# A change to a kernel

A Trainium2 kernel in raw Bass. Each change is traced through the code before it is run; then its result is given, and at the end why.

## The inputs

From the reference program:

~~~python
kernel_name = 'mk_xattn_ffn_d2_seqx_r8_77e9d5'
~~~

The reference program's inputs, by name, type and shape:

~~~text
x: float32 [4, 256, 256]
itok_BxS_13_99985: int32 [4, 256]
ctx_2048: float32 [4, 256, 256]
L0_ffn_weight: bfloat16 [256, 256]
L1_xattn_Wq: float32 [256, 256]
L1_xattn_bq: float32 [256]
L1_xattn_Wkv: float32 [256, 512]
L1_xattn_bkv: float32 [512]
L1_xattn_Wp: float32 [256, 256]
L1_xattn_bp: float32 [256]
L1_ffn_weight: float32 [256, 256]
L1_ffn_bias: float32 [256]
~~~

## The kernel

This version passes the check below. Parts that the changes do not touch are left out, as marked.

~~~python
from contextlib import ExitStack
import concourse.bass as bass
from concourse import mybir
P = 128
F32 = mybir.dt.float32
BF16 = mybir.dt.bfloat16
I16 = mybir.dt.int16
I32 = mybir.dt.int32
F16 = mybir.dt.float16
U8 = mybir.dt.uint8
ALU = mybir.AluOpType
ACT = mybir.ActivationFunctionType
AX = mybir.AxisListType
EPS = 1e-5
ROUND = 1.5 * 2.0 ** 23
E4M3_MAX = 448.0
E4M3_MIN_NORMAL = 2.0 ** -6
E4M3_ROUND = 1.5 * 2.0 ** 20
E4M3_SHIFT = 2.0 ** 20
LN255 = 5.541263545158426
VOCAB = 12500
FIRST_MAINS = 3
QT_BANK = 5
KEY_PARTS = (4, 6)
NORM_AT = 4
PARTS = 3
PAIRS = 4
PT = 4
UNPACK_LAG = 6
WEIGH_LAG = 7
FILLERS = 4
BIAS_AT = 9
HALF_UNIT = 2.0 ** 24
DIVIDE_AT = 9
TURN_AT = 9
COPY_AT = 10
PROJECT_AT = 11
ADD_AT = 15
UNITS = ((0, 1), (2, 3), (4, 5), (6,), (7,))
ROOTS = ((0, 2), (2, 4), (4, 7), (7, 8))
BY_ACT = 2
def build(nc, x, tok, ctx_in, w8, wq, bq, wkv, bkv, wp, bp, wt, bt, scratch, out):
    T = x.shape[0] * x.shape[1]
    D = x.shape[2]
    NT = T // P
    NK = ctx_in.shape[0] * ctx_in.shape[1]
    KT = NK // P
    E = ctx_in.shape[0]
    C = D // P
    H = 16
    HD = D // H
    NP = H // 2
    PER = VOCAB // E
    SCALE = 1.0 / HD ** 0.5
    assert (T, D, NK, E) == (1024, 256, 1024, 4)
    x_v = x.rearrange("b s d -> (b s) d").rearrange("(p t) d -> p t d", t=NT)
# ... lines 57 to 60 left out
    with ExitStack() as st:
        def sb(name, shape, dt=F32):
            return st.enter_context(nc.sbuf_tensor(name, shape, dt))
        def sem(name):
            return st.enter_context(nc.semaphore(name))
        xs = sb("xs", [P, NT, D])
        hs = sb("hs", [P, NT, D])
        tokens = sb("tokens", [P, NT], I32)
# ... lines 69 to 96 left out
        bq_b = sb("bq_b", [P, D])
        bp_b = sb("bp_b", [P, D])
        bt_b = sb("bt_b", [P, D])
        identf = sb("identf", [P, P])
        identb = sb("identb", [P, P], BF16)
        onesf = sb("onesf", [P, P])
# ... lines 103 to 151 left out
        G = 2
        NG = NT // G
# ... lines 154 to 168 left out
        PW = NK + NK // 2
# ... lines 170 to 179 left out
        ps = st.enter_context(nc.psum_tensor("ps", [P, 8, 512], F32))
        TRB = [4, 5]
        KVB = [6, 7, 2, 3]
        NS = 3
        PV_BANKS = [6, 7]
        ld_ctx = [sem("ld_ctx0"), sem("ld_ctx1")]
        ld_x, ld_tok, ld_wkv, ld_bkv = sem("ld_x"), sem("ld_tok"), sem("ld_wkv"), sem("ld_bkv")
        ld_w8, ld_wt, ld_wq, ld_wp, ld_b = sem("ld_w8"), sem("ld_wt"), sem("ld_wq"), sem("ld_wp"), sem("ld_b")
        scattered, ld_sorted, ld_order = sem("scattered"), sem("ld_sorted"), sem("ld_order")
        stored = sem("stored")
# ... lines 190 to 204 left out
        y_full, y_added = sem("y_full"), sem("y_added")
        kround, kd_ready, krest1 = sem("kround"), sem("kd_ready"), sem("krest1")
        khi, kmid, klo = sem("khi"), sem("kmid"), sem("klo")
        keys_zeroed = sem("keys_zeroed")
        keys_turned = [sem(f"keys_turned{r}") for r in range(KT)]
        vmax_ready, vdiag_ready, vn_ready, vals_ready = sem("vmax_ready"), sem("vdiag_ready"), sem("vn_ready"), sem("vals_ready")
        scaled_wp = sem("scaled_wp")
        hmax_ready, hinv_ready, hdiv_ready, fe_ready = sem("hmax_ready"), sem("hinv_ready"), sem("hdiv_ready"), sem("fe_ready")
        sab_ready, zeros_ready, nmr3_ready, qdiv_ready = sem("sab_ready"), sem("zeros_ready"), sem("nmr3_ready"), sem("qdiv_ready")
        h8_ready, h8T_full, h8T_ready = sem("h8_ready"), sem("h8T_full"), sem("h8T_ready")
        o8_full, o8_ready, x2_ready = sem("o8_full"), sem("o8_ready"), sem("x2_ready")
        h3T_full, h3T_ready, q_full, qraw_ready = sem("h3T_full"), sem("h3T_ready"), sem("q_full"), sem("qraw_ready")
        qinv_ready, qint_ready, qcopy_ready = sem("qinv_ready"), sem("qint_ready"), sem("qcopy_ready")
        qT_full, qT_by_act = sem("qT_full"), sem("qT_by_act")
        q_turned = [sem(f"q_turned{t}") for t in range(NT)]
        s_full, max_ready, scaled_max, bias_ready = sem("s_full"), sem("max_ready"), sem("scaled_max"), sem("bias_ready")
        exp_done, unpacked, pv_done = sem("exp_done"), sem("unpacked"), sem("pv_done")
        turned = [sem(f"turned{i}") for i in range(PAIRS)]
        linv_ready, att_ready, x3b_ready = sem("linv_ready"), sem("att_ready"), sem("x3b_ready")
        attT_full, attT_ready, proj_full, x3_ready = sem("attT_full"), sem("attT_ready"), sem("proj_full"), sem("x3_ready")
        unpacked_last = sem("unpacked_last")
        h4T_full, h4T_ready, tern_full, x4_ready = sem("h4T_full"), sem("h4T_ready"), sem("tern_full"), sem("x4_ready")
        def pair_turned(eng, t, w):
            eng.wait_ge(turned[w % PAIRS], t * (16 * (NP // PAIRS)) + 16 * (w // PAIRS + 1))
        def prob_of(w):
            return (prob_low if w % PAIRS < 2 else prob_high)[:, w % 2, :]
        def before(t, u, d=1):
            return (t, u - d) if u >= d else (t - 1, u - d + H)
        def count(t, u):
            return t * H + (u + 1)
        def first_tile(t):
            return t == 0
        def score_buffer(k, u):
            return (k * H + u) % NS
        def score_banks(k, u):
            first = 2 * score_buffer(k, u)
            return ps[:, first:first + 2, :].rearrange("p a n -> p (a n)")
        def tiles(engine, body):
            for t in range(NT):
                body(t, t % NS)
        job_list = [("main", t) for t in range(FIRST_MAINS)] + [("extra", e) for e in range(1, E)]
        job_list += [("main", t) for t in range(FIRST_MAINS, NT)]
        JOBS = len(job_list)
        def sums_step(t):
            return FIRST_MAINS + E + 1 + t // 2 if t <= FIRST_MAINS else t + E + 1
        def tiles_at(step):
            return [t for t in range(NT) if sums_step(t) == step]
        TURN_BANKS = [4, 5, 2, 3, 4]
        PRODUCT_BANKS = [0, 1, 0, 1, 5]
        block = st.enter_context(nc.Block())
        @block.sync
        def _(sp):
            for g in range(2):
                sp.dma_start(ctx[:, 4 * g:4 * g + 4, :], ctx_v[:, 4 * g:4 * g + 4, :]).then_inc(ld_ctx[g], 16)
            sp.dma_start(wkv_s[:, :, :], wkv.rearrange("(c p) n -> p c n", p=P)).then_inc(ld_wkv, 16)
            sp.dma_start(w8_s[:, :, :], w8.rearrange("(c p) n -> p c n", p=P)).then_inc(ld_w8, 16)
            sp.dma_start(wt_s[:, :, :], wt.rearrange("(c p) n -> p c n", p=P)).then_inc(ld_wt, 16)
            sp.dma_start(wq_s[:, :, :], wq.rearrange("(c p) n -> p c n", p=P)).then_inc(ld_wq, 16)
            sp.dma_start(wp_s[:, :, :], wp.rearrange("(c p) n -> p c n", p=P)).then_inc(ld_wp, 16)
            for b_s, b in ((bq_b, bq), (bp_b, bp), (bt_b, bt)):
                sp.dma_start(b_s[:, :], b.partition_broadcast(P)).then_inc(ld_b, 16)
            sp.wait_ge(scattered, 16 * NT)
            sp.dma_start(xs[:, :, :], sorted_v[:, :, 0:D]).then_inc(ld_sorted, 16)
            sp.dma_start(token_of[:, :].unsqueeze(2), sorted_v[:, :, D:D + 1].bitcast(I32),
                         allow_slow_non_contiguous=True).then_inc(ld_order, 16)
            sp.wait_ge(consts, 6)
            sp.wait_ge(klo, 1)
            for r in range(KT):
                for a in range(2):
                    sp.dma_start_transpose(keysT[:, a, :, r * P:(r + 1) * P],
                                           ksplit[:, r * H:(r + 1) * H, :, :].rearrange("p a s d -> p (a s d)")).then_inc(
                                               keys_turned[r], 16)
            sp.wait_ge(zeros_ready, 1)
            for i in range(2):
                for r in range(i * KT // 2, (i + 1) * KT // 2):
                    sp.wait_ge(keys_turned[r], 32)
                for a in range(2):
                    other = slice(P // 2, P) if a == 0 else slice(0, P // 2)
                    sp.dma_start(keysT[other, a, :, i * NK // 2:(i + 1) * NK // 2],
                                 zeros[other, :].unsqueeze(1).broadcast_to([P // 2, NP, NK // 2])).then_inc(keys_zeroed, 16)
            def attention(t, k):
                for w in range(NP):
                    sp.wait_ge(exp_done, count(t, 2 * w + 1))
                    if not (first_tile(t) and w < PAIRS):
                        sp.wait_ge(pv_done, count(*before(t, 2 * w + 1, 2 * PAIRS)))
                    else:
                        for i in range(max(1, w * PW // NK), (w * PW + PW - 1) // NK + 1):
                            sp.wait_ge(q_turned[i], 16)
                    sp.dma_start_transpose(rawT[:, w % PAIRS, :, :], prob_of(w)).then_inc(turned[w % PAIRS], 16)
            sp.wait_ge(vals_ready, 1)
            for t in range(1, NT):
                sp.wait_ge(qint_ready, (1, 3)[t // (NT // 2)])
                sp.wait_ge(qcopy_ready, (2, 3)[t // (NT // 2)])
                sp.dma_start_transpose(qT[:, t, :, :], qint[:, t, :, :].rearrange("p h x -> p (h x)")).then_inc(q_turned[t], 16)
            sp.wait_ge(qT_full, 1)
            tiles(sp, attention)
        @block.gpsimd
        def _(pool):
            n = [0]
            def step(ins):
                n[0] += 1
                ins.then_inc(pool_done, 1)
                pool.wait_ge(pool_done, n[0])
            g = nc.gpsimd
            g.memset(identf[:, :], 0.0).then_inc(consts, 1)
            g.memset(identb[:, :], 0.0).then_inc(consts, 1)
            g.memset(onesf[:, :], 1.0).then_inc(consts, 1)
            g.memset(half[:, :], -0.5).then_inc(consts, 1)
            g.memset(zeros[:, :].bitcast(F32), 0.0).then_inc(zeros_ready, 1)
# ... lines 314 to 330 left out
            def inverse_root(lo, hi, signal=None):
                step(g.tensor_scalar(vareps[:, lo:hi], mv[:, lo:hi, 1], EPS, None, ALU.add))
                root = g.tensor_tensor(rstd[:, lo:hi], vareps[:, lo:hi], half[:, 0:hi - lo], ALU.pow)
                if signal is None:
                    step(root)
                else:
                    root.then_inc(signal, 1)
# ... lines 338 to 365 left out
            for k in range(2):
                part = slice(k * NT // 2, (k + 1) * NT // 2)
                pool.wait_ge(qdiv_ready, k + 1)
                g.tensor_scalar(qscale[:, part, :], qdiv[:, part, :], SCALE, None, ALU.mult).then_inc(qinv_ready, 1)
            def exp_bias(t, u):
                pool.wait_ge(max_ready, count(t, u))
                if not (first_tile(t) and u < 4):
                    pool.wait_ge(exp_done, count(*before(t, u, 4)))
                slot = slice(u % 4, u % 4 + 1)
                g.tensor_scalar(ebias[:, slot], nmax[:, slot], qscale[:, t, u:u + 1], LN255,
                                ALU.mult, ALU.add).then_inc(bias_ready, 1)
            def unpack(t, u):
                w, half_of = u // 2, u % 2
                if half_of == 0:
                    pair_turned(pool, t, w)
                    if not (first_tile(t) and u < 2 * PT):
                        pool.wait_ge(pv_done, count(*before(t, u, 2 * PT)))
                part = slice(half_of * KT // 4, (half_of + 1) * KT // 4)
                g.tensor_copy(byteT[:, w % PT, part, :, :],
                              rawT[:, w % PAIRS, part, :].bitcast(U8).rearrange(
                                  "p b (q j) -> p b j q", j=2)).then_inc(unpacked, 1)
            def attention(t, k):
                for u in range(H):
                    exp_bias(t, u)
                    if not (first_tile(t) and u < UNPACK_LAG):
                        unpack(*before(t, u, UNPACK_LAG))
                    if u in (BIAS_AT, BIAS_AT + 1):
                        part = slice((u - BIAS_AT) * P, (u - BIAS_AT + 1) * P)
                        g.tensor_tensor(xs[:, t, part], xs[:, t, part], bp_b[:, part], ALU.add).then_inc(x3b_ready, 1)
            pool.wait_ge(ld_b, 48)
            pool.wait_ge(h3_ready, NT)
            pool.wait_ge(qinv_ready, 2)
            tiles(pool, attention)
            def fourth_root(i):
                pool.wait_ge(sums4_ready, ROOTS[i][1])
                inverse_root(*ROOTS[i], rstd4)
            def scatter_output(i):
                pool.wait_ge(x4_ready, i + 1)
                for t in UNITS[i]:
                    g.indirect_dma_start(out_rows, bass.IndirectOffsetOnAxis(ap=token_of[:, t:t + 1], axis=0),
                                         x4[:, t, :], None).then_inc(stored, 16)
            fourth_root(0)
            for u in range(H - UNPACK_LAG, H - 2 * BY_ACT):
                unpack(NT - 1, u)
            fourth_root(1)
            fourth_root(2)
            pool.wait_ge(ld_order, 16)
            scatter_output(0)
            scatter_output(1)
            fourth_root(3)
            for i in range(2, len(UNITS)):
                scatter_output(i)
            pool.wait_ge(stored, 16 * NT)
        @block.scalar
        def _(act):
# ... lines 421 to 426 left out
            for g in range(2):
                act.wait_ge(ctxT_full, 2 * g + 2)
                a.copy(ctxT[:, 1, 512 * g:512 * g + 512], ps[:, 2 * g + 1, :]).then_inc(ctxT_by_act, 1)
            def copy_hT(j):
                act.wait_ge(hT_full, j + 1)
                if j >= 2:
                    act.wait_ge(z_full, j - 1)
                a.copy(hT[:, j % 2, 0:C, :], ps[:, TRB[0], 0:D].rearrange("p (c q) -> p c q", c=C)).then_inc(hT_ready, 1)
            def copy_guT(j):
                act.wait_ge(guT_full, j + 1)
                if j >= 2:
                    act.wait_ge(y_full, j - 1)
                a.copy(guT[:, j % 2, :, :], ps[:, TRB[1], 0:D].rearrange("p (c q) -> p c q", c=C)).then_inc(guT_ready, 1)
            def second_norm(t):
                act.wait_ge(rstd2, t + 1)
                a.activation(hs[:, t, :], xs[:, t, :], ACT.Identity, bias=nmr[:, t:t + 1],
                             scale=rstd[:, t:t + 1]).then_inc(h2_ready, 1)
            def key_parts(s):
                k3 = krest[:, :, :, :].rearrange("p r h d -> p (r h) d")
                for i, (need, done) in enumerate(((kd_ready, khi), (krest1, kmid))):
                    if s - KEY_PARTS[i] in (0, 1):
                        rows = slice((s - KEY_PARTS[i]) * KT * H // 2, (s - KEY_PARTS[i] + 1) * KT * H // 2)
                        act.wait_ge(need, 1)
                        a.copy(ksplit[:, rows, i, :], k3[:, rows, :]).then_inc(done, 1)
            copy_hT(0)
            for s in range(JOBS + 3):
# ... lines 453 to 470 left out
            def copy_h8(g):
                act.wait_ge(h8T_full, g + 1)
                if g >= 2:
                    act.wait_ge(o8_full, g - 1)
                a.copy(h8T[:, g % 2, :, :].rearrange("p c q -> p (c q)"),
                       ps[:, 6 + g % 2, :].bitcast(BF16)[:, 0:G * D]).then_inc(h8T_ready, 1)
            def scale_o8(g):
                act.wait_ge(o8_full, g + 1)
                if g >= 2:
                    act.wait_ge(x2_ready, g - 1)
                else:
                    act.wait_ge(sab_ready, 1)
                a.activation(o8[:, g % 2, :], ps[:, g % 2, :], ACT.Copy, scale=sab[:, 0:1]).then_inc(o8_ready, 1)
# ... lines 484 to 488 left out
            def copy_group(g, full, dst, bank, free_after, signal):
                act.wait_ge(full, g + 1)
                if g >= 2:
                    act.wait_ge(free_after, g - 1)
                a.copy(dst[:, g % 2, :, :].rearrange("p c q -> p (c q)"), ps[:, bank, :]).then_inc(signal, 1)
            def third_norm(k):
                act.wait_ge(nmr3_ready, k + 1)
                for t in range(k * NT // 2, (k + 1) * NT // 2):
                    a.activation(hs[:, t, :], xs[:, t, :], ACT.Identity, bias=nmr[:, t:t + 1],
                                 scale=rstd[:, t:t + 1]).then_inc(h3_ready, 1)
            third_norm(0)
# ... lines 500 to 504 left out
            for k in range(2):
                rows = slice(k * NT // 2 * H, (k + 1) * NT // 2 * H)
                act.wait_ge(qint_ready, 1 + k)
                for i in range(1 + k, PARTS):
                    a.copy(ksplit[:, rows, i, :], ksplit[:, rows, 0, :]).then_inc(qcopy_ready, 1)
                if k == 0:
                    act.wait_ge(qT_full, 1)
                    a.copy(qT[:, 0, :, :].rearrange("p j q -> p (j q)"), ps[:, QT_BANK, :].bitcast(BF16)).then_inc(qT_by_act, 1)
            def head_exp(t, k, u):
                w = u // 2
                act.wait_ge(bias_ready, count(t, u))
                if u % 2 == 0 and not (first_tile(t) and w < PAIRS):
                    pair_turned(act, *((t, w - PAIRS) if w >= PAIRS else (t - 1, w - PAIRS + NP)))
                if u % 2 == 0:
                    probs = prob_of(w)[:, 0:NK // 2].bitcast(U8).rearrange("p (b q j) -> p b q j", q=P, j=2)
                    s_in = score_banks(k, u).rearrange("p (b j q) -> p b q j", j=2, q=P)
                else:
                    probs, s_in = prob_of(w)[:, NK // 2:PW], score_banks(k, u)
                a.activation(probs, s_in, ACT.Exp,
                             bias=ebias[:, u % 4:u % 4 + 1], scale=qscale[:, t, u:u + 1],
                             accum_out=lsum[:, t, u:u + 1]).then_inc(exp_done, 1)
            def copy_att(t):
                act.wait_ge(attT_full, t + 1)
                if t >= 2:
                    act.wait_ge(proj_full, t - 1)
                a.copy(attT[:, t % 2, :, :].rearrange("p c q -> p (c q)"),
                       ps[:, PV_BANKS[t % 2], 0:D]).then_inc(attT_ready, 1)
            def attention(t, k):
                for u in range(H):
                    head_exp(t, k, u)
                    if u == COPY_AT and not first_tile(t):
                        copy_att(t - 1)
            tiles(act, attention)
            def copy_h4(i):
                act.wait_ge(h4T_full, i + 1)
                if i >= 2:
                    act.wait_ge(tern_full, i - 1)
                n4 = len(UNITS[i]) * C
                a.copy(hT[:, i % 2, 0:n4, :].rearrange("p c q -> p (c q)"),
                       ps[:, TURN_BANKS[i], 0:n4 * P]).then_inc(h4T_ready, 1)
            def unpack_last(w):
                pair_turned(act, NT - 1, w)
                act.wait_ge(pv_done, count(NT - 1, 2 * w - 2 * PT))
                a.copy(byteT[:, w % PT, :, :, :],
                       rawT[:, w % PAIRS, 0:KT // 2, :].bitcast(U8).rearrange("p b (q j) -> p b j q", j=2)).then_inc(unpacked_last, 1)
            unpack_last(NP - 2)
            copy_h4(0)
            unpack_last(NP - 1)
            copy_h4(1)
            copy_att(NT - 1)
            for i in range(2, len(UNITS)):
                copy_h4(i)
        @block.vector
        def _(dve):
            v = nc.vector
            n = [0]
            def step(ins):
                n[0] += 1
                ins.then_inc(dve_done, 1)
                dve.wait_ge(dve_done, n[0])
            dve.wait_ge(ld_tok, 16)
            for e in range(1, E):
                last = v.tensor_scalar(ge[:, e - 1, :], tokens[:, :], float(PER * e), None, ALU.is_ge)
            step(last)
            v.tensor_scalar(mask[:, 0, :], ge[:, 0, :], -1.0, 1.0, ALU.mult, ALU.add)
            for e in range(1, E - 1):
                v.tensor_tensor(mask[:, e, :], ge[:, e - 1, :], ge[:, e, :], ALU.subtract)
            v.tensor_copy(mask[:, E - 1, :], ge[:, E - 2, :]).then_inc(mask_ready, 1)
            dve.wait_ge(colsum_full, 1)
            v.tensor_copy(colsum[:, :], ps[0:E * NT, 4, 0:P]).then_inc(colsum_ready, 1)
            dve.wait_ge(ranks_full, 1)
            step(v.tensor_tensor(ranks[:, :, :], ps[:, 5, 0:E * NT].rearrange("p (e t) -> p e t", e=E), mask[:, :, :],
                                 ALU.mult))
            step(v.tensor_reduce(dest_f[:, :], ranks[:, :, :].rearrange("p e t -> p t e"), AX.X, ALU.add))
            v.tensor_copy(dest[:, :], dest_f[:, :]).then_inc(dest_ready, 1)
            step(v.tensor_copy(starts[:, :], ps[:, 5, E * NT:E * NT + E]))
            dve.wait_ge(rowid_ready, 4)
            step(v.tensor_scalar(expert[:, :, :], rowid[:, :, :], starts[:, 1:2], None, ALU.is_ge))
            for e in range(2, E):
                step(v.scalar_tensor_tensor(expert[:, :, :], rowid[:, :, :], starts[:, e:e + 1], expert[:, :, :],
                                            ALU.is_ge, ALU.add))
            v.tensor_tensor(is_main[:, :], expert[:, 0, :], expert[:, 1, :], ALU.is_equal)
            v.tensor_copy(tile_expert[:, :], expert[:, 1, :])
# ... lines 588 to 599 left out
            def wide_wait():
                wide_uses[0] += 1
                dve.wait_ge(wide_full, wide_uses[0])
            def wide_free(ins):
                ins.then_inc(wide_used, 1)
                dve.wait_ge(wide_used, wide_uses[0])
            def fp8_round(t, e, q, signal):
                step(v.tensor_scalar(e.bitcast(I32), t.bitcast(I32), 0x7F800000, None, ALU.bitwise_and))
                step(v.tensor_scalar(e, e, E4M3_MIN_NORMAL, E4M3_ROUND, ALU.max, ALU.mult))
                step(v.tensor_tensor(t, t, e, ALU.add))
                v.tensor_tensor(q, t, e, ALU.subtract).then_inc(signal, 1)
            def weights(r):
                if r == 0:
                    dve.wait_ge(ld_w8, 16)
                    v.tensor_reduce(wamax[:, :], w8_s[:, :, :], AX.XY, ALU.max,
                                    apply_absolute_value=True).then_inc(w_ready, 1)
                if r == 1:
                    wide_wait()
# ... lines 618 to 629 left out
            def first_norm_sums():
                dve.wait_ge(ld_sorted, 16)
                for t in range(NT):
                    v.bn_stats(stats[:, t, :], xs[:, t, :]).then_inc(dve_done, 1)
                n[0] += NT
                dve.wait_ge(dve_done, n[0])
                for t in range(NT):
                    last = v.bn_aggr(mv[:, t, :], stats[:, t, :])
                last.then_inc(sums1_ready, 1)
            dve.wait_ge(ld_bkv, 16)
            for r in range(KT):
                dve.wait_ge(kv_full, r + 1)
                v.tensor_tensor(kv[:, r, :], ps[:, KVB[r % 4], :], bkv_b[:, :], ALU.add).then_inc(kv_ready, 1)
                if r == NORM_AT:
                    first_norm_sums()
# ... lines 645 to 651 left out
            def background(s):
# ... lines 653 to 656 left out
                if s in (1, 2):
# ... lines 658 to 660 left out
                    k2 = kq[:, part, :, :].rearrange("p r h d -> p (r h d)")
                    v.tensor_scalar(k2, k2, ROUND, ROUND, ALU.add, ALU.subtract).then_inc(kround, 1)
                if s in (3, 4):
                    c = s - 3
                    v.tensor_reduce(vmax[:, c * P:(c + 1) * P], kv[:, :, D + c * P:D + (c + 1) * P].rearrange("p r c -> p c r"),
                                    AX.X, ALU.max, apply_absolute_value=True).then_inc(vmax_ready, 1)
                if s == 6:
                    wide_wait()
# ... lines 669 to 698 left out
            def largest_h(t):
                dve.wait_ge(h2_ready, t + 1)
                v.tensor_reduce(hmax[:, t:t + 1], hs[:, t, :], AX.X, ALU.max,
                                apply_absolute_value=True).then_inc(hmax_ready, 1)
            def gate(j):
                z = ps[:, j % 2, 0:D]
                dve.wait_ge(sig_ready, j + 1)
                step(v.tensor_tensor(zz[:, j % 2, :], z, sig[:, j % 2, :], ALU.mult))
                if j >= 2:
                    dve.wait_ge(guT_full, j - 1)
                v.tensor_tensor(gu[:, j % 2, :], z, zz[:, j % 2, :], ALU.mult).then_inc(gu_ready, 1)
            def add_expert(j):
                y = ps[:, 2 + j % 2, 0:D]
                dve.wait_ge(y_full, j + 1)
                kind, which = job_list[j]
                if kind == "extra":
                    dve.wait_ge(extra_ready, 2 * which)
                    row, rows_mask = xs[:, first_tiles[which - 1], :], extra_mask[:, which - 1:which]
                else:
                    row, rows_mask = xs[:, which, :], is_main[:, which:which + 1]
                v.scalar_tensor_tensor(row, y, rows_mask, row, ALU.mult, ALU.add).then_inc(y_added, 1)
                dve.wait_ge(y_added, j + 1)
            def second_sums(t):
                step(v.bn_stats(stats[:, t, :], xs[:, t, :]))
                v.bn_aggr(mv[:, t, :], stats[:, t, :]).then_inc(sums2_ready, 1)
# ... lines 724 to 746 left out
            def tokens_of(a, g):
                return a[:, G * g:G * g + G, :].rearrange("p t d -> p (t d)")
            def take_exponent(g):
                dve.wait_ge(fe_ready, g + 1)
                e = fe[:, g, :].bitcast(I32)
                v.tensor_scalar(e, e, 0x7F800000, 0x00400000, ALU.bitwise_and, ALU.bitwise_or).then_inc(dve_done, 1)
                n[0] += 1
            def add_unit(g):
                dve.wait_ge(hdiv_ready, g + 1)
                v.scalar_tensor_tensor(tokens_of(hs, g), fe[:, g, :], E4M3_MIN_NORMAL * E4M3_ROUND, tokens_of(hs, g),
                                       ALU.max, ALU.add).then_inc(dve_done, 1)
                n[0] += 1
            def subtract_unit(g):
                if g >= 2:
                    dve.wait_ge(h8T_full, g - 1)
                v.scalar_tensor_tensor(h8[:, g % 2, :], fe[:, g, :], E4M3_MIN_NORMAL * E4M3_ROUND, tokens_of(hs, g),
                                       ALU.max, ALU.subtract).then_inc(h8_ready, 1)
# ... lines 764 to 774 left out
            def norm_tiles(lo, hi, signal):
                for t in range(lo, hi):
                    v.tensor_scalar(hs[:, t, :], xs[:, t, :], mv[:, t, 0:1], rstd[:, t:t + 1],
                                    ALU.subtract, ALU.mult).then_inc(signal, 1)
            def group_sums(g):
                for t in range(G * g, G * g + G):
                    v.bn_stats(stats[:, t, :], xs[:, t, :]).then_inc(dve_done, 1)
                n[0] += G
                dve.wait_ge(dve_done, n[0])
                for t in range(G * g, G * g + G):
                    last = v.bn_aggr(mv[:, t, :], stats[:, t, :])
                return last
            def negative_means(k):
                part = slice(k * NT // 2, (k + 1) * NT // 2)
                dve.wait_ge(rstd3, k + 1)
                v.scalar_tensor_tensor(nmr[:, part], mv[:, part, 0], -1.0, rstd[:, part],
                                       ALU.mult, ALU.mult).then_inc(nmr3_ready, 1)
            for g in range(NG):
                dve.wait_ge(o8_ready, g + 1)
                v.tensor_tensor(tokens_of(xs, g), tokens_of(xs, g), o8[:, g % 2, :], ALU.add).then_inc(x2_ready, 1)
                dve.wait_ge(x2_ready, g + 1)
                last = group_sums(g)
# ... lines 797 to 801 left out
            dve.wait_ge(vn_ready, 1)
            v.tensor_scalar(vals[:, :, :], vq[:, :, :], ROUND, ROUND, ALU.add, ALU.subtract).then_inc(vals_ready, 1)
            def head_max(t, k, u):
                dve.wait_ge(s_full, count(t, u))
                if not (first_tile(t) and u < 4):
                    dve.wait_ge(bias_ready, count(*before(t, u, 4)))
                v.tensor_reduce(nmax[:, u % 4:u % 4 + 1], score_banks(k, u), AX.X, ALU.max,
                                negate=True).then_inc(max_ready, 1)
            dve.wait_ge(ld_b, 48)
            bq_g = bq_b[:, :].unsqueeze(1).broadcast_to([P, G, D])
            for k in range(2):
                for g in range(k * NG // 2, (k + 1) * NG // 2):
                    dve.wait_ge(q_full, g + 1)
                    v.tensor_tensor(qraw[:, G * g:G * g + G, :, :].rearrange("p t h d -> p t (h d)"),
                                    ps[:, 4 + g, :].rearrange("p (t d) -> p t d", d=D), bq_g,
                                    ALU.add).then_inc(qraw_ready, 1)
                dve.wait_ge(qraw_ready, (k + 1) * NG // 2)
                h2 = NT // 2
                part = slice(k * h2, (k + 1) * h2)
                step(v.tensor_reduce(qmax[:, part, :], qraw[:, part, :, :], AX.X, ALU.max, apply_absolute_value=True))
                v.tensor_scalar(qdiv[:, part, :], qmax[:, part, :], 1.0 / 127.0, 1e-8 / SCALE, ALU.mult, ALU.max).then_inc(qdiv_ready, 1)
                dve.wait_ge(qdiv_ready, k + 1)
                step(v.reciprocal(qinv[:, part, :], qdiv[:, part, :]))
                step(v.tensor_tensor(qraw[:, part, :, :], qraw[:, part, :, :],
                                     qinv[:, part, :].unsqueeze(3).broadcast_to([P, h2, H, HD]), ALU.mult))
                if k == 0:
                    for r in range(KT):
                        dve.wait_ge(keys_turned[r], 32)
                for i in range(1 + k):
                    v.tensor_scalar(ksplit[:, k * h2 * H:(k + 1) * h2 * H, i, :],
                                    qraw[:, part, :, :].rearrange("p t h d -> p (t h) d"), ROUND, ROUND,
                                    ALU.add, ALU.subtract).then_inc(qint_ready, 1)
            def invert_sums(t):
                dve.wait_ge(exp_done, count(t, H - 1))
                v.reciprocal(linv[:, :], lsum[:, t, :]).then_inc(linv_ready, 1)
            def add_projection(t):
                dve.wait_ge(proj_full, t + 1)
                dve.wait_ge(x3b_ready, 2 * t + 2)
                v.tensor_tensor(xs[:, t, :], ps[:, PV_BANKS[t % 2], D:2 * D], xs[:, t, :], ALU.add).then_inc(x3_ready, 1)
            def divide(t, k):
                dve.wait_ge(linv_ready, t + 1)
                dve.wait_ge(pv_done, count(t, H - 1))
                v.tensor_tensor(att[:, t, :].rearrange("p (h d) -> p h d", d=HD),
                                ps[:, PV_BANKS[t % 2], 0:D].rearrange("p (h d) -> p h d", d=HD),
                                linv[:, :].unsqueeze(2).broadcast_to([P, H, HD]), ALU.mult).then_inc(att_ready, 1)
            def attention(t, k):
                for u in range(H):
                    head_max(t, k, u)
                    if u == 1 and not first_tile(t):
                        invert_sums(t - 1)
                    if u == DIVIDE_AT and not first_tile(t):
                        divide(t - 1, k - 1)
                    if u == ADD_AT and not first_tile(t):
                        add_projection(t - 1)
            tiles(dve, attention)
            def unit(a, i):
                return a[:, UNITS[i][0]:UNITS[i][-1] + 1, :].rearrange("p t d -> p (t d)")
            def fourth_sums(lo, hi):
                for t in range(lo, hi):
                    v.bn_stats(stats[:, t, :], xs[:, t, :]).then_inc(dve_done, 1)
                n[0] += hi - lo
                dve.wait_ge(dve_done, n[0])
                for t in range(lo, hi):
                    v.bn_aggr(mv[:, t, :], stats[:, t, :]).then_inc(sums4_ready, 1)
            def fourth_norm(i):
                dve.wait_ge(rstd4, [k for k, (lo, hi) in enumerate(ROOTS) if lo <= UNITS[i][0] < hi][0] + 1)
                norm_tiles(UNITS[i][0], UNITS[i][-1] + 1, h4_ready)
            def output_base(i):
                step(v.tensor_tensor(x4[:, UNITS[i][0]:UNITS[i][-1] + 1, :], xs[:, UNITS[i][0]:UNITS[i][-1] + 1, :],
                                     bt_b[:, :].unsqueeze(1).broadcast_to([P, len(UNITS[i]), D]), ALU.add))
            def add_ternary(i):
                dve.wait_ge(tern_full, i + 1)
                v.tensor_tensor(unit(x4, i), ps[:, PRODUCT_BANKS[i], 0:len(UNITS[i]) * D], unit(x4, i), ALU.add).then_inc(x4_ready, 1)
            last_tile = NT - 1
            dve.wait_ge(x3_ready, NT - 1)
            fourth_sums(0, 2)
            fourth_sums(2, 4)
            fourth_norm(0)
            fourth_sums(4, 7)
            invert_sums(last_tile)
            fourth_norm(1)
            output_base(0)
            output_base(1)
            add_ternary(0)
            fourth_norm(2)
            divide(last_tile, last_tile)
            add_ternary(1)
            output_base(2)
            fourth_norm(3)
            add_projection(last_tile)
            dve.wait_ge(x3_ready, NT)
            fourth_sums(last_tile, NT)
            output_base(3)
            add_ternary(2)
            fourth_norm(4)
            output_base(4)
            for i in range(3, len(UNITS)):
                add_ternary(i)
        @block.tensor
        def _(pe):
            m = nc.tensor
            pe.wait_ge(idents, 3)
            def keep_warm(n, bank):
                for i in range(n):
                    m.transpose(ps[:, bank, :].bitcast(BF16)[:, i % 8 * P:(i % 8 + 1) * P], identb[:, :], identb[:, :])
            pe.wait_ge(mask_ready, 1)
            masks = mask[:, :, :].rearrange("p e t -> p (e t)")
            pairs = E * NT
            m.matmul(ps[0:pairs, 4, 0:P], masks, onesf[:, :], start=True, stop=True).then_inc(colsum_full, 1)
            m.matmul(ps[:, 5, 0:pairs], tri[:, :], masks, start=True, stop=False)
            pe.wait_ge(colsum_ready, 1)
            m.matmul(ps[:, 5, 0:pairs], colsum[:, :], tri[0:pairs, 0:pairs], start=False, stop=True)
            m.matmul(ps[:, 5, pairs:pairs + E], colsum[:, :], tri[0:pairs, 0:pairs:NT], start=True,
                     stop=True).then_inc(ranks_full, 1)
            for g in range(2):
                pe.wait_ge(ld_ctx[g], 16)
                for c in range(C):
                    for r in range(4):
                        last = m.transpose(ps[:, 2 * g + c, r * P:(r + 1) * P], ctx[:, 4 * g + r, c * P:(c + 1) * P],
                                           identf[:, :])
                    last.then_inc(ctxT_full, 1)
            def weights(r):
                wide = ps[:, 5, :]
                if r == 1:
                    pe.wait_ge(w_ready, 1)
                    pe.wait_ge(sched_ready, 1)
                    m.transpose(wide[0:1, 0:P], wamax[:, 0:1], identf[:, :]).then_inc(wide_full, 1)
                if r == 2:
                    pe.wait_ge(w_ready, 2)
                    pe.wait_ge(wide_used, 1)
                    m.matmul(wide[:, 0:1], onesf[0:1, :], w1[:, 1:2], start=True, stop=True).then_inc(wide_full, 1)
                if r == KT - 1:
                    pe.wait_ge(w_ready, 3)
# ... lines 935 to 964 left out
            def expert_product(j, bank, lhs, full):
                kind, which = job_list[j]
                e = which if kind == "extra" else tile_experts[which]
                for c in range(C):
                    last = m.matmul(ps[:, bank, 0:D], lhs[:, c, :], ctxT_e[:, c, e, :], start=(c == 0), stop=(c == C - 1))
                last.then_inc(full, 1)
# ... lines 971 to 990 left out
            def expert_gu(j):
                pe.wait_ge(gu_ready, j + 1)
                if j >= 1:
                    pe.wait_ge(guT_ready, j)
                else:
                    pe.wait_ge(wide_used, 3)
                for c in range(C):
                    last = m.transpose(ps[:, TRB[1], c * P:(c + 1) * P], gu[:, j % 2, c * P:(c + 1) * P], identf[:, :])
                last.then_inc(guT_full, 1)
# ... lines 1000 to 1026 left out
            pe.wait_ge(wide_used, 6)
            m.transpose(ps[0:1, 7, 0:P], hmax1[:, 0:1], identf[:, :]).then_inc(wide_full, 1)
            pe.wait_ge(hmax_ready, NT + 2)
            pe.wait_ge(wide_used, 7)
            m.matmul(ps[:, 7, 0:2], onesf[0:1, :], h1[:, 1:3], start=True, stop=True).then_inc(wide_full, 1)
            pe.wait_ge(sab_ready, 1)
            for g in range(3):
# ... lines 1034 to 1036 left out
            def h8_turn(g):
                pe.wait_ge(h8_ready, g + 1)
                if g >= 2:
                    pe.wait_ge(h8T_ready, g - 1)
                h8t = ps[:, 6 + g % 2, :].bitcast(BF16)
                for c in range(G * C):
                    last = m.transpose(h8t[:, c * P:(c + 1) * P], h8[:, g % 2, c * P:(c + 1) * P], identb[:, :])
                last.then_inc(h8T_full, 1)
            def h8_product(g):
                pe.wait_ge(h8T_ready, g + 1)
                if g >= 2:
                    pe.wait_ge(o8_ready, g - 1)
                for i in range(G):
                    for c in range(C):
                        last = m.matmul(ps[:, g % 2, i * D:(i + 1) * D], h8T[:, g % 2, i * C + c, :], w8T[:, c, :],
                                        start=(c == 0), stop=(c == C - 1))
                last.then_inc(o8_full, 1)
# ... lines 1054 to 1063 left out
            def turn_group(g, src, bank, need, full):
                pe.wait_ge(need, G * g + G)
                for t in range(G * g, G * g + G):
                    for c in range(C):
                        k = (t % G) * C + c
                        last = m.transpose(ps[:, bank, k * P:(k + 1) * P], src[:, t, c * P:(c + 1) * P], identf[:, :])
                last.then_inc(full, 1)
            def product_group(g, lhs, w, bank, need, full):
                pe.wait_ge(need, g + 1)
                for i in range(G):
                    for c in range(C):
                        last = m.matmul(ps[:, bank, i * D:(i + 1) * D], lhs[:, g % 2, i * C + c, :], w[:, c, :],
                                        start=(c == 0), stop=(c == C - 1))
                last.then_inc(full, 1)
# ... lines 1078 to 1082 left out
            def scores(t, k, u):
                if not (first_tile(t) and u < NS):
                    pe.wait_ge(exp_done, count(*before(t, u, NS)))
                if u == 0 and not first_tile(t):
                    pe.wait_ge(q_turned[t], 16)
                bank = 2 * score_buffer(k, u)
                for b in range(2):
                    last = m.matmul(ps[:, bank + b, :], qT[:, t, u // 2, :], keysT[:, u % 2, u // 2, 512 * b:512 * b + 512],
                                    start=True, stop=True)
                last.then_inc(s_full, 1)
            keep_warm(8, 3)
# ... lines 1094 to 1100 left out
            keep_warm(8, 3)
            def weigh(t, k, u, fillers=True):
                if t == NT - 1 and u % 2 == 0 and u >= H - 2 * BY_ACT:
                    pe.wait_ge(unpacked_last, u // 2 - NP + BY_ACT + 1)
                elif u % 2 == 0:
                    pe.wait_ge(unpacked, t * H + u + 2)
                else:
                    pair_turned(pe, t, u // 2)
                if u == 0 and t >= 2:
                    pe.wait_ge(x3_ready, t - 1)
                if fillers:
                    idle = ps[:, PV_BANKS[t % 2], D:2 * D].bitcast(BF16)
                    for i in range(FILLERS):
                        m.transpose(idle[:, i * P:(i + 1) * P], identb[:, :], identb[:, :])
                out = ps[:, PV_BANKS[t % 2], u * HD:(u + 1) * HD]
                for r in range(KT):
                    if u % 2 == 0:
                        probT = byteT[:, (u // 2) % PT, r // 2, r % 2, :]
                    else:
                        probT = rawT[:, (u // 2) % PAIRS, KT // 2 + r, :]
                    last = m.matmul(out, probT.bitcast(F16), vals[:, r, u * HD:(u + 1) * HD],
                                    start=(r == 0), stop=(r == KT - 1))
                last.then_inc(pv_done, 1)
            def att_turn(t):
                pe.wait_ge(att_ready, t + 1)
                for c in range(C):
                    last = m.transpose(ps[:, PV_BANKS[t % 2], c * P:(c + 1) * P], att[:, t, c * P:(c + 1) * P], identf[:, :])
                last.then_inc(attT_full, 1)
            def project(t, c):
                if c == 0:
                    pe.wait_ge(attT_ready, t + 1)
                    pe.wait_ge(scaled_wp, 1)
                last = m.matmul(ps[:, PV_BANKS[t % 2], D:2 * D], attT[:, t % 2, c, :], wp_s[:, c, :],
                                start=(c == 0), stop=(c == C - 1))
                if c == C - 1:
                    last.then_inc(proj_full, 1)
            def attention(t, k):
                final = t == NT - 1
                for u in range(H):
                    if u + NS < H:
                        scores(t, k, u + NS)
                    elif not final:
                        scores(t + 1, k + 1, u + NS - H)
                    if u in (TURN_AT, PROJECT_AT, PROJECT_AT + 1) and not first_tile(t):
                        if u == TURN_AT:
                            att_turn(t - 1)
                        else:
                            project(t - 1, u - PROJECT_AT)
                        weigh(t, k, u - WEIGH_LAG, fillers=False)
                    elif u >= WEIGH_LAG:
                        weigh(t, k, u - WEIGH_LAG)
                    elif not first_tile(t):
                        weigh(t - 1, k - 1, u - WEIGH_LAG + H)
            def h4_turn(i):
                pe.wait_ge(h4_ready, UNITS[i][-1] + 1)
                if i == 4:
                    pe.wait_ge(h4T_ready, 1)
                k4 = 0
                for t in UNITS[i]:
                    for c in range(C):
                        last = m.transpose(ps[:, TURN_BANKS[i], k4 * P:(k4 + 1) * P], hs[:, t, c * P:(c + 1) * P], identf[:, :])
                        k4 += 1
                last.then_inc(h4T_full, 1)
            def ternary(i):
                pe.wait_ge(h4T_ready, i + 1)
                if i in (2, 3):
                    pe.wait_ge(x4_ready, i - 1)
                for k4 in range(len(UNITS[i])):
                    for c in range(C):
                        last = m.matmul(ps[:, PRODUCT_BANKS[i], k4 * D:(k4 + 1) * D], hT[:, i % 2, k4 * C + c, :], wtT[:, c, :],
                                        start=(c == 0), stop=(c == C - 1))
                last.then_inc(tern_full, 1)
            pe.wait_ge(vals_ready, 1)
            pe.wait_ge(keys_zeroed, 4 * 16)
            pe.wait_ge(qT_by_act, 1)
            for u in range(NS):
                scores(0, 0, u)
            pe.wait_ge(qraw_ready, NG)
            tiles(pe, attention)
            def late_weigh(u):
                weigh(NT - 1, NT - 1, u)
            late_weigh(9)
            pe.wait_ge(exp_done, NT * H)
            keep_warm(8, TURN_BANKS[3])
            h4_turn(0)
            late_weigh(10)
            late_weigh(11)
            ternary(0)
            late_weigh(12)
            late_weigh(13)
            h4_turn(1)
            ternary(1)
            late_weigh(14)
            late_weigh(15)
            att_turn(NT - 1)
            h4_turn(2)
            project(NT - 1, 0)
            project(NT - 1, 1)
            ternary(2)
            h4_turn(3)
            ternary(3)
            keep_warm(8, TURN_BANKS[3])
            h4_turn(4)
            ternary(4)
_NAMES = ["x", "itok_BxS_13_99985", "ctx_2048", "L0_ffn_weight", "L1_xattn_Wq", "L1_xattn_bq", "L1_xattn_Wkv",
          "L1_xattn_bkv", "L1_xattn_Wp", "L1_xattn_bp", "L1_ffn_weight", "L1_ffn_bias"]
def kernel(**inputs):
    import numpy as np
    import concourse.bacc as bacc
    from concourse.bass_utils import run_bass_kernel_spmd
    nc = bacc.Bacc("TRN2", target_bir_lowering=False, num_devices=1)
    arrays, args = {}, []
    for name in _NAMES:
        a = np.ascontiguousarray(inputs[name])
        arrays[f"in_{name}"] = a
        args.append(nc.dram_tensor(f"in_{name}", a.shape, mybir.dt.from_np(a.dtype), kind="ExternalInput").ap())
    shape = inputs["x"].shape
    out = nc.dram_tensor("out_0", shape, mybir.dt.float32, kind="ExternalOutput").ap()
    scratch = nc.dram_tensor("scratch", (shape[0] * shape[1], shape[2] + 1), mybir.dt.float32, kind="Internal").ap()
# ... lines 1220 to 1223 left out
~~~

## The check

Each version is built for the chip and then run in the instruction-level simulator with its race detector on. The run must end, and the outputs must be finite and agree with the reference within bounds. A version can fail by a data race, a semaphore race, a deadlock, NaN or inf, wrong values, a read of memory that it has not written, or a refusal by the build. The simulator fills memory that was never written with NaN and refuses most reads of bytes that still belong to an earlier tile.

## Change 1, to the kernel above

~~~diff
--- before.py
+++ after.py
@@ -29,13 +29,13 @@
 UNPACK_LAG = 6
 WEIGH_LAG = 7
 FILLERS = 4
-BIAS_AT = 9
 HALF_UNIT = 2.0 ** 24
 DIVIDE_AT = 9
 TURN_AT = 9
 COPY_AT = 10
-PROJECT_AT = 11
-ADD_AT = 15
+PROJECT_AT = 12
+RESIDUAL_AT = 11
+MOVE_AT = 15
 UNITS = ((0, 1), (2, 3), (4, 5), (6,), (7,))
 ROOTS = ((0, 2), (2, 4), (4, 7), (7, 8))
 BY_ACT = 2
@@ -220,7 +220,7 @@
         s_full, max_ready, scaled_max, bias_ready = sem("s_full"), sem("max_ready"), sem("scaled_max"), sem("bias_ready")
         exp_done, unpacked, pv_done = sem("exp_done"), sem("unpacked"), sem("pv_done")
         turned = [sem(f"turned{i}") for i in range(PAIRS)]
-        linv_ready, att_ready, x3b_ready = sem("linv_ready"), sem("att_ready"), sem("x3b_ready")
+        linv_ready, att_ready = sem("linv_ready"), sem("att_ready")
         attT_full, attT_ready, proj_full, x3_ready = sem("attT_full"), sem("attT_ready"), sem("proj_full"), sem("x3_ready")
         unpacked_last = sem("unpacked_last")
         h4T_full, h4T_ready, tern_full, x4_ready = sem("h4T_full"), sem("h4T_ready"), sem("tern_full"), sem("x4_ready")
@@ -389,9 +389,6 @@
                     exp_bias(t, u)
                     if not (first_tile(t) and u < UNPACK_LAG):
                         unpack(*before(t, u, UNPACK_LAG))
-                    if u in (BIAS_AT, BIAS_AT + 1):
-                        part = slice((u - BIAS_AT) * P, (u - BIAS_AT + 1) * P)
-                        g.tensor_tensor(xs[:, t, part], xs[:, t, part], bp_b[:, part], ALU.add).then_inc(x3b_ready, 1)
             pool.wait_ge(ld_b, 48)
             pool.wait_ge(h3_ready, NT)
             pool.wait_ge(qinv_ready, 2)
@@ -529,11 +526,16 @@
                     act.wait_ge(proj_full, t - 1)
                 a.copy(attT[:, t % 2, :, :].rearrange("p c q -> p (c q)"),
                        ps[:, PV_BANKS[t % 2], 0:D]).then_inc(attT_ready, 1)
+            def move_sum(t):
+                act.wait_ge(proj_full, t + 1)
+                a.copy(xs[:, t, :], ps[:, PV_BANKS[t % 2], D:2 * D]).then_inc(x3_ready, 1)
             def attention(t, k):
                 for u in range(H):
                     head_exp(t, k, u)
                     if u == COPY_AT and not first_tile(t):
                         copy_att(t - 1)
+                    if u == MOVE_AT and not first_tile(t):
+                        move_sum(t - 1)
             tiles(act, attention)
             def copy_h4(i):
                 act.wait_ge(h4T_full, i + 1)
@@ -552,7 +554,9 @@
             unpack_last(NP - 1)
             copy_h4(1)
             copy_att(NT - 1)
-            for i in range(2, len(UNITS)):
+            copy_h4(2)
+            move_sum(NT - 1)
+            for i in range(3, len(UNITS)):
                 copy_h4(i)
         @block.vector
         def _(dve):
@@ -834,10 +838,6 @@
             def invert_sums(t):
                 dve.wait_ge(exp_done, count(t, H - 1))
                 v.reciprocal(linv[:, :], lsum[:, t, :]).then_inc(linv_ready, 1)
-            def add_projection(t):
-                dve.wait_ge(proj_full, t + 1)
-                dve.wait_ge(x3b_ready, 2 * t + 2)
-                v.tensor_tensor(xs[:, t, :], ps[:, PV_BANKS[t % 2], D:2 * D], xs[:, t, :], ALU.add).then_inc(x3_ready, 1)
             def divide(t, k):
                 dve.wait_ge(linv_ready, t + 1)
                 dve.wait_ge(pv_done, count(t, H - 1))
@@ -851,8 +851,6 @@
                         invert_sums(t - 1)
                     if u == DIVIDE_AT and not first_tile(t):
                         divide(t - 1, k - 1)
-                    if u == ADD_AT and not first_tile(t):
-                        add_projection(t - 1)
             tiles(dve, attention)
             def unit(a, i):
                 return a[:, UNITS[i][0]:UNITS[i][-1] + 1, :].rearrange("p t d -> p (t d)")
@@ -888,7 +886,6 @@
             add_ternary(1)
             output_base(2)
             fourth_norm(3)
-            add_projection(last_tile)
             dve.wait_ge(x3_ready, NT)
             fourth_sums(last_tile, NT)
             output_base(3)
@@ -1126,12 +1123,17 @@
                 for c in range(C):
                     last = m.transpose(ps[:, PV_BANKS[t % 2], c * P:(c + 1) * P], att[:, t, c * P:(c + 1) * P], identf[:, :])
                 last.then_inc(attT_full, 1)
+            def residual(t):
+                pe.wait_ge(attT_ready, t + 1)
+                total = ps[:, PV_BANKS[t % 2], D:2 * D]
+                m.matmul(total, identf[:, :], xs[:, t, :], start=True, stop=False)
+                m.matmul(total, onesf[0:1, :], bp_b[0:1, :], start=False, stop=False)
             def project(t, c):
                 if c == 0:
                     pe.wait_ge(attT_ready, t + 1)
                     pe.wait_ge(scaled_wp, 1)
                 last = m.matmul(ps[:, PV_BANKS[t % 2], D:2 * D], attT[:, t % 2, c, :], wp_s[:, c, :],
-                                start=(c == 0), stop=(c == C - 1))
+                                start=False, stop=(c == C - 1))
                 if c == C - 1:
                     last.then_inc(proj_full, 1)
             def attention(t, k):
@@ -1141,9 +1143,11 @@
                         scores(t, k, u + NS)
                     elif not final:
                         scores(t + 1, k + 1, u + NS - H)
-                    if u in (TURN_AT, PROJECT_AT, PROJECT_AT + 1) and not first_tile(t):
+                    if u in (TURN_AT, RESIDUAL_AT, PROJECT_AT, PROJECT_AT + 1) and not first_tile(t):
                         if u == TURN_AT:
                             att_turn(t - 1)
+                        elif u == RESIDUAL_AT:
+                            residual(t - 1)
                         else:
                             project(t - 1, u - PROJECT_AT)
                         weigh(t, k, u - WEIGH_LAG, fillers=False)
@@ -1171,6 +1175,7 @@
                                         start=(c == 0), stop=(c == C - 1))
                 last.then_inc(tern_full, 1)
             pe.wait_ge(vals_ready, 1)
+            pe.wait_ge(ld_b, 48)
             pe.wait_ge(keys_zeroed, 4 * 16)
             pe.wait_ge(qT_by_act, 1)
             for u in range(NS):
@@ -1194,6 +1199,7 @@
             late_weigh(15)
             att_turn(NT - 1)
             h4_turn(2)
+            residual(NT - 1)
             project(NT - 1, 0)
             project(NT - 1, 1)
             ternary(2)
~~~

### Trace

1. The hunks in order.
 - Constants: `BIAS_AT` and `ADD_AT` go; `PROJECT_AT` becomes 12; `RESIDUAL_AT` = 11 and `MOVE_AT` = 15 appear.
 - Semaphore `x3b_ready` goes.
 - Pool loses the in-place bias add on `xs[:, t, part]`.
 - Scalar gains `move_sum`: PSUM bank `PV_BANKS[t % 2]`, columns 256:512, into `xs[:, t, :]`, incrementing `x3_ready`. It is called at u = 15 and in the tail.
 - Vector loses `add_projection` in the loop and the tail.
 - Tensor gains `residual`, two matmuls into columns 256:512; `project` never starts a group; a `ld_b` wait is added; the tail gets `residual(NT - 1)`.

2. Names. The printed users of `x3b_ready`, `BIAS_AT` and `ADD_AT` are all removed in the diff: the pool loop, `add_projection` and the vector loop. No printed line keeps a dead name.

3. Operands of `residual`. The first matmul has `identf` [128,128] as stationary and `xs[:, t, :]` [128,256] as moving, both F32, giving identity.T @ xs = xs. The second has `onesf[0:1, :]` [1,128] and `bp_b[0:1, :]` [1,256], K = 1, so every output row receives the bias. The output is 256 fp32 columns, 1024 bytes in one bank. `weights` already multiplies by `onesf[0:1, :]`, and a group of K = 128 followed by K = 32 is already accumulated in bank 5. In `move_sum`, ACT reads PSUM and writes F32 SBUF, which the engine table permits.

4. Does the accumulation group survive from `residual` to the last `project`? In tile t = 1: u = 9 runs `att_turn(0)` in bank 6, u = 11 `residual(0)`, u = 12 `project(0, 0)`, u = 13 `project(0, 1)`. Between them run `weigh(1, 4)` and `weigh(1, 5)`, whose `start=(r == 0)` falls in bank 7, and scores in banks 0 to 5. The Trainium skill's PSUM page says a `first_mm` clears the bits of its whole bank on the written quadrants and leaves data alone. No other start touches bank 6 in that interval. `residual` starts with `start=True`, sets bits on columns 256:512, and three `start=False` matmuls add to them. Earlier filler transposes in those columns are overwritten. The sum is xs + bp + att·wp, as before, with another rounding order.

5. Does that start damage columns 0:256? `residual` first waits `attT_ready >= t + 1`, so `copy_att(t)` has finished reading them, and it follows `att_turn`, which waited for `att_ready` after `divide`. No later reader of those columns exists for the tile, and bank access against ACT is ordered.

6. Is `xs` complete when PE reads it? The last writer in the printed lines is the vector add with `x2_ready`, on which the vector engine itself waits for each g before `group_sums`. Later it increments `qraw_ready`, and PE waits `qraw_ready >= NG` before `tiles(pe, attention)`. That order carries to every `residual`. The Pool writer is gone, so no other engine changes xs in the loop.

7. Is `bp_b` loaded? Three DMAs each add 16 to `ld_b`; PE waits for 48, the full total, so no partial completion can satisfy it. `onesf` and `identf` are already covered by `idents` and earlier uses.

8. Can `move_sum` overwrite `xs[:, t, :]` while something reads it? It waits `proj_full >= t + 1`; that increment is on the last project matmul, behind `residual` on PE. The tensor page states that matmuls complete in program order, so the read is done. The third norm's reads by ACT and the statistics reads by vector precede `h3_ready` and `nmr3_ready`, which feed the query work that PE already waited for. This closes.

9. Bank reuse after the move. `weigh(t, ..., 0)` for t >= 2 waits `x3_ready >= t - 1`. For t = 2 it needs 1, which `move_sum(0)` gives at the end of tile 1; for t = 7 it needs 6, met once tiles 0 to 5 are moved. `x3_ready` has one increment per tile, only from ACT, reaching 7 in the loop and 8 in the tail. No different increments compete.

10. Removed vector waits. `add_projection` also waited for `proj_full`. Could `invert_sums(t)` now overwrite `linv` under `divide(t - 1)`? `divide(0)` raises `att_ready`; PE waits for it at u = 9 of tile 1, then issues the scores of tile 2 at u = 13. Vector takes `head_max(2, 0)` after `s_full` for them, before `invert_sums(1)` at u = 1. In the tail, the `x3_ready >= 7` wait covers `divide(6)`. The order remains.

11. Loop deadlock. ACT at u = 10 waits in `copy_att(t - 1)` for `att_turn` at PE u = 9; PE there needs only exp through u = 9 for `scores(t, 12)`. At PE u = 11, `scores(t, 14)` needs exp 11, issued after the copy. At ACT u = 15, `move_sum` needs PE u = 13, whose `scores(t + 1, 0)` needs exp 13, already issued; `weigh(t, 4)` and `weigh(t, 5)` before it need unpacking and transposes of pair 2, depending on exps up to 8. No cycle forms.

12. Tail. ACT runs `copy_h4(1)`, `copy_att(7)`, `copy_h4(2)`, `move_sum(7)`. PE runs `att_turn(7)`, `h4_turn(2)`, `residual(7)`, two projects, `ternary(2)`. `copy_h4(2)` needs `h4T_full` 3 and `tern_full` 1, both ahead of `residual`; `h4_turn(2)` needs `h4_ready` 6 from `fourth_norm(2)`, before vector's `divide(7)`. `move_sum(7)` needs `proj_full` 8, which precedes `ternary(2)`. Vector then passes `x3_ready >= 8` and computes the last statistics; `fourth_norm(3)` for tile 6 already precedes that wait, so `h4_turn(3)` is served. `copy_h4(3)` needs `tern_full` 2, long past. The tail progresses.

13. Weighing. The riskiest access is the three-part accumulation in a bank shared with attention output; it is closed by the `attT_ready` wait and by `weigh` of the neighbouring tile using the other bank. The rewritten `xs` is closed by `proj_full`. Left-out lines, including the scaling of `wp_s`, are not altered. No fault is found, so the forecast is a pass.

Verdict before the run: it passes the check (chance of passing: 88 in 100).

### Result

The version passed the check. It also gave the right result on a Trainium2 chip.

## Why change 1 passed

A near version failed with a data race:

~~~text
PsumBankConflict: PSUM bank conflict (core 0): PE WRITE(ps) and the earlier Activation READ(ps) both use PSUM bank 6, partitions 0-31, and nothing orders them: the earlier instruction is Activation instruction #112 and engine PE is only synchronized with Activation instructions through #111.
Prior Instruction I-1429 : ACT TensorCopy wait:S[attT_full]>=1 out=[dt.float32@attT_set:[[512, 128], [1, 256]]] in=[dt.float32@ps_set+3072:[[4096, 128], [1, 256]]]  update:S[attT_ready]++1
[cut]
~~~

From that version to this one:

~~~diff
--- before.py
+++ after.py
@@ -34,7 +34,7 @@
 TURN_AT = 9
 COPY_AT = 10
-PROJECT_AT = 11
-RESIDUAL_AT = 10
-MOVE_AT = 14
+PROJECT_AT = 12
+RESIDUAL_AT = 11
+MOVE_AT = 15
 UNITS = ((0, 1), (2, 3), (4, 5), (6,), (7,))
 ROOTS = ((0, 2), (2, 4), (4, 7), (7, 8))
@@ -1125,4 +1125,5 @@
                 last.then_inc(attT_full, 1)
             def residual(t):
+                pe.wait_ge(attT_ready, t + 1)
                 total = ps[:, PV_BANKS[t % 2], D:2 * D]
                 m.matmul(total, identf[:, :], xs[:, t, :], start=True, stop=False)
~~~

The change most easily breaks where `residual` writes columns 256:512 of a PV bank whose columns 0:256 the scalar engine may still be copying. The columns are disjoint, but the Trainium skill's PSUM page says that PE and ScalarE must not use one bank and quadrant at once, whatever the address.

The near version shows this. PE wrote bank 6 against an Activation read waiting on `attT_full` >= 1, at offset 3072 = 6 × 512. This is `copy_att(0)`. PE was synchronized only through #111 and the copy is #112. That agrees with `RESIDUAL_AT = 10`: `scores(t, 13)` waits for exp 10, which the scalar engine issues just before the copy.

The two versions differ in three constants and one wait. `pe.wait_ge(attT_ready, t + 1)` in `residual` waits for the increment on the copy itself. With `RESIDUAL_AT = 11`, `scores(t, 14)` also waits for exp 11, issued after the copy, so inside the loop the move likely orders the pair as well (not run alone). In the tail no scores precede `residual(NT - 1)`, and `h4_turn(2)` does not wait for `copy_att(NT - 1)`; there only the new wait orders them.

The accumulation then holds: one `start=True`, then `start=False` matmuls, with no other start in that bank.

The trace in hindsight. The forecast was right. Step 5 decides it: `residual` waits for `attT_ready`, so `copy_att` has finished reading the bank before PE writes it. Step 11 also records that exp 11 follows the copy.

One sentence of step 6 is false as written: with the Pool writer gone, the scalar engine still changes `xs` in the loop, through `move_sum`. Step 8 orders that write behind `residual` by `proj_full`, so the conclusion of step 6 stands. Recounts agree: `x3_ready` reaches 7 in the loop and 8 in the tail, `ld_b` reaches 48, `copy_h4(2)` needs `tern_full` 1, and 32 is the K of the second matmul in the earlier group.

Step 7 rests on `idents`, whose increments are left out, and step 6 on the printed writers of `xs` only. The pass settles, for the run, the tail order of step 12 and the accumulation of step 4; the chip gave the right result as well.

To carry over. When a matmul is added to a PSUM bank that another engine still reads, check that PE waits for that read's own increment, or for a later one that implies it, at every call, tail included, even if the columns are disjoint.
